# A change to a kernel

A Trainium2 kernel in raw Bass. Each change is traced through the code before it is run; then its result is given, and at the end why.

## The inputs

From the reference program:

~~~python
kernel_name = 'mk_adaln_ffn_d1_seqx_r2_032373'
_drawn_inputs = setup_inputs
def setup_inputs(seed: int=0):
    np.random.seed(seed)
    _w = jnp.asarray
    def _rec_inputs():
        import jax
        import jax.numpy as jnp
        _rk = jax.random.key(seed)
        x = -0.000125 + 0.9999 * jax.random.normal(jax.random.fold_in(_rk, 1), (2, 2048, 512), jnp.float32)
        _lenS = 2048 - jax.random.randint(jax.random.fold_in(_rk, 7), (2,), 0, max(1, 2048 // 4) + 1, jnp.int32)
        _lenS2 = 2048 - jax.random.randint(jax.random.fold_in(_rk, 8), (2,), 0, max(1, 2048 // 4) + 1, jnp.int32)
        cond_1024 = jax.random.uniform(jax.random.fold_in(_rk, 11), (2, 512), jnp.float32, 0.0, 0.999927)
        return (x, cond_1024)
    x, cond_1024 = _rec_inputs()
    def _L0_cond_setup():
        import jax, jax.numpy as jnp
        import numpy as np
        DT = 0.001
        key = jax.random.key(seed)
        k1, k2 = jax.random.split(key)
        inputs = jax.random.normal(k1, (16, 1024, 512), dtype=jnp.float32)
        initial_state = jax.random.uniform(k2, (16, 512), dtype=jnp.float32)
        return {'inputs': inputs, 'initial_state': initial_state}
    _L0_cond_all = _L0_cond_setup()
    _L0_cond_in = {k: v for k, v in _L0_cond_all.items() if k in ()}
    del _L0_cond_all
    def _L0_ffn_setup():
        import jax, jax.numpy as jnp
        import numpy as np
        B, S, D = (4, 1024, 512)
        N_EXPERTS, EXPERT_SIZE = (16, 128)
        WIDTH = N_EXPERTS * EXPERT_SIZE
        key = jax.random.key(seed)
        k_x, k_w1, k_w2, k_g = jax.random.split(key, 4)
        x = jax.random.normal(k_x, (B, S, D), dtype=jnp.float32)
        w1 = jax.random.normal(k_w1, (D, WIDTH), dtype=jnp.float32) / np.sqrt(D).astype(np.float32)
        b1 = jnp.zeros((WIDTH,), dtype=jnp.float32)
        w2 = jax.random.normal(k_w2, (WIDTH, D), dtype=jnp.float32) / np.sqrt(WIDTH).astype(np.float32)
        b2 = jnp.zeros((D,), dtype=jnp.float32)
        return {'x': x, 'w1': w1, 'b1': b1, 'w2': w2, 'b2': b2}
    _L0_ffn_all = _L0_ffn_setup()
    _L0_ffn_in = {k: v for k, v in _L0_ffn_all.items() if k in ('w1', 'b1', 'w2', 'b2')}
    del _L0_ffn_all
    return {'x': x, 'cond_1024': cond_1024, 'L0_ffn_w1': _L0_ffn_in['w1'], 'L0_ffn_b1': _L0_ffn_in['b1'], 'L0_ffn_w2': _L0_ffn_in['w2'], 'L0_ffn_b2': _L0_ffn_in['b2']}
def setup_inputs(seed=0):
    import zlib
    import numpy as np
    out = dict(_drawn_inputs(seed))
    spreads = {'L0_ffn_b1': (0.0, 0.8), 'L0_ffn_b2': (0.0, 0.8)}
    factors = {}
    for name, (base, spread) in spreads.items():
        noise = np.random.default_rng([zlib.crc32(name.encode()), seed]).standard_normal(out[name].shape)
        drawn = base * np.exp(spread * noise) if base else spread * noise
        out[name] = jnp.asarray(drawn.astype(out[name].dtype))
    for name, factor in factors.items():
        out[name] = (out[name] * factor).astype(out[name].dtype)
    return out
~~~

## The kernel

This version passes the check below. Parts that the changes do not touch are left out, as marked.

~~~python
from contextlib import ExitStack
import numpy as np
import concourse.bass as bass
from concourse import mybir
ALU = mybir.AluOpType
ACT = mybir.ActivationFunctionType
AXIS = mybir.AxisListType
F32 = mybir.dt.float32
BF16 = mybir.dt.bfloat16
I32 = mybir.dt.int32
P = 128
DT = 0.001
PER_DT = float(np.float32(1.0 / float(np.float32(DT))))
def spike_ffn(nc, x, x_turned, cond, cond_cols, w1, w_pairs, b1_cols, b2, out):
    B, S, D = x.shape
    F = w1.shape[1]
    BLK = S // P
    DC = D // P
    FC = F // P
    NE = B * DC
    ROWS = B * S
    XQ = 4
# ... lines 23 to 35 stand in the diff
    out_rows = out.rearrange("b s d -> (b s) d")
    x_rows = x.rearrange("b s d -> (b s) d")
# ... lines 38 to 40 left out
    with ExitStack() as ctx:
        def sb(name, shape, dt=F32):
            return ctx.enter_context(nc.sbuf_tensor(name, shape, dt))
        def sem(name):
            return ctx.enter_context(nc.semaphore(name))
        def psum(name):
# ... lines 47 to 53 stand in the diff
        under = [sb(f"under{b}", [P, DC, P]) for b in range(B)]
        idle_part = sb("idle_part", [P, D])
        idle_base = sb("idle_base", [P, D])
        idle_row = sb("idle_row", [P, D])
# ... lines 58 to 64 stand in the diff
        up_to = sb("up_to", [P, P])
        ones = sb("ones", [P, P])
# ... lines 67 to 80 left out
        part_i = sb("part_i", [P, 1], I32)
# ... lines 82 to 84 left out
        slot_name = sb("slot_name", [P, P])
        sixteen_i = sb("sixteen_i", [P, NE], I32)
        sixteen_f = sb("sixteen_f", [P, NE])
        blocks_under = sb("blocks_under", [P, NE])
# ... lines 89 to 91 left out
        valid = sb("valid", [P, NE])
# ... lines 93 to 96 left out
        under_16 = sb("under_16", [P, NE, BLK])
        tokens_under = sb("tokens_under", [P, NE])
# ... lines 99 to 108 stand in the diff
        from_general = sb("from_general", [P, 1], I32)
        general_x = sb("general_x", [P, D])
# ... lines 111 to 121 stand in the diff
        w2_sb = w_sb[:, :, 1, :]
# ... lines 123 to 129 stand in the diff
        own_after = again[:, 3, :]
        own_init = again[:, 4:6, :]
# ... lines 132 to 136 left out
        own_row = again[:, 11, :]
# ... lines 138 to 142 left out
        ps_turn = psum("ps_turn")
        ps_met = psum("ps_met")
        ps_small = psum("ps_small")
# ... lines 146 to 159 stand in the diff
        const_ready = sem("const_ready")
        ones_ready = sem("ones_ready")
        pool_step = sem("pool_step")
        dve_step = sem("dve_step")
# ... lines 164 to 170 left out
        table_rows_ready = sem("table_rows_ready")
# ... lines 172 to 177 left out
        idle_part_ready = sem("idle_part_ready")
        sixteen_listed = sem("sixteen_listed")
# ... lines 180 to 191 stand in the diff
        odd_ready = sem("odd_ready")
        checks_summed = sem("checks_summed")
        redo_ready = sem("redo_ready")
        strip_first_ready = sem("strip_first_ready")
        strips_summed = sem("strips_summed")
        strips_copied = sem("strips_copied")
        idle_summed = sem("idle_summed")
        idle_copied = sem("idle_copied")
# ... lines 200 to 206 stand in the diff
        row_ready = sem("row_ready")
        singles_scattered = sem("singles_scattered")
# ... lines 209 to 216 left out
        again_hidden_summed = sem("again_hidden_summed")
        again_hidden_ready = sem("again_hidden_ready")
        again_out_summed = sem("again_out_summed")
# ... lines 220 to 223 left out
        def over(ap, n):
            return ap.rearrange("p (t o) -> p t o", o=1).to_broadcast([P, ap.shape[1], n])
        def along(ap, m):
            return ap.rearrange("p (o k) -> p o k", o=1).to_broadcast([P, m, ap.shape[1]])
        def own(b):
            return slice(b * DC, (b + 1) * DC)
# ... lines 230 to 233 left out
        def _(sp):
# ... lines 235 to 258 left out
            load_x(14)
            load_x(15)
# ... lines 261 to 269 stand in the diff
            for b, q in ((0, 0), (0, 3), (0, 1), (0, 2), (1, 3), (1, 0), (1, 1), (1, 2)):
                store_idle(b, q)
            for b in range(B):
                sp.wait_ge(idle_stored[b], 16 * XQ)
            sp.wait_ge(singles_scattered, 16 * NE)
            sp.wait_ge(general_scattered, 16)
        @block.gpsimd
        def _(pool):
            steps = [0]
            def chain(ins):
                steps[0] += 1
                ins.then_inc(pool_step, 1)
                pool.wait_ge(pool_step, steps[0])
# ... lines 283 to 286 left out
            pool.iota(part_i[:, :], pattern=[[1, 1]], base=0, channel_multiplier=1).then_inc(const_ready, 1)
            pool.iota(slot_i[:, :], pattern=[[1, P]], base=1, channel_multiplier=0).then_inc(const_ready, 1)
            pool.iota(sixteen_i[:, :], pattern=[[P * P, NE]], base=0, channel_multiplier=P).then_inc(const_ready, 1)
            pool.affine_select(out=up_to[:, :], in_=ones[:, :], compare_op=ALU.is_ge, fill=0.0, base=0,
                               pattern=[[1, P]], channel_multiplier=-1).then_inc(const_ready, 1)
            pool.wait_ge(first_columns_ready, 1)
            pool.affine_select(out=ident[:, :], in_=ident[:, :], compare_op=ALU.not_equal, fill=1.0, base=0,
                               pattern=[[-1, P]], channel_multiplier=1).then_inc(const_ready, 1)
            pool.affine_select(out=upper[:, :], in_=ones[:, :], compare_op=ALU.is_gt, fill=0.0, base=0,
# ... lines 296 to 302 stand in the diff
                    col = b * DC + c
                    pool.indirect_dma_start(out=rates[:, col, :], out_offset=None, in_=x_sixteen,
                                            in_offset=bass.IndirectOffsetOnAxis(ap=sixteen_at[:, col:col + 1], axis=0)
# ... lines 306 to 310 left out
            def add_idle(b, begin, end):
                for t in range(begin, end):
# ... lines 313 to 326 stand in the diff
                    pool.wait_ge(general_listed, 1)
                    pool.indirect_dma_start(out=general_x[:, :], out_offset=None, in_=x_rows,
                                            in_offset=bass.IndirectOffsetOnAxis(ap=from_general[:, :], axis=0)
                                            ).then_inc(general_got, 16)
                pool.wait_ge(idle_stored[b], 16 * XQ)
                for c in range(DC):
                    col = b * DC + c
                    pool.wait_ge(table_rows_ready, c + 1)
                    add_row(to_single[:, col:col + 1], table_row[c])
            pool.wait_ge(redo_ready, 1)
            redo = redo_count(pool)
            pool.wait_ge(row_ready, 1)
            pool.indirect_dma_start(out=out_rows, out_offset=bass.IndirectOffsetOnAxis(ap=to_general[:, :], axis=0),
                                    in_=new_row, in_offset=None, bounds_check=last_row, oob_is_err=False
                                    ).then_inc(general_scattered, 16)
# ... lines 342 to 347 stand in the diff
                    with pool.Fori(1, redo) as tile:
                        pool.wait_ge(again_at_ready, tile + b * BLK)
                        pool.sem_inc(passed, 1)
                        pool.indirect_dma_start(out=own_x, out_offset=None, in_=x_rows,
                                                in_offset=bass.IndirectOffsetOnAxis(ap=own_at_i[:, :], axis=0)
                                                ).then_inc(again_got, 16)
                        pool.wait_ge(again_row_ready, tile + b * BLK)
                        pool.sem_inc(passed, 1)
# ... lines 356 to 364 left out
        def _(act):
            steps = [0]
            def chain(ins):
                steps[0] += 1
                ins.then_inc(act_step, 1)
                act.wait_ge(act_step, steps[0])
            act.dma_start(b1_col[:, :], b1_cols).then_inc(b1_in, 16)
            def table_chunk(m, part):
                act.wait_ge(w_in[m], 16)
                weights = table_hidden[:, m, part]
                chain(act.activation(weights, weights, ACT.Relu, bias=b1_col[:, m:m + 1], scale=PER_DT))
                act.activation(weights, weights, ACT.Identity, bias=minus_relu_b1[:, m:m + 1]).then_inc(table_hidden_ready, 1)
# ... lines 377 to 383 left out
            act.activation(relu_b1[:, :], b1_col[:, :], ACT.Relu).then_inc(relu_b1_ready, 1)
# ... lines 385 to 389 left out
            for m in range(2, FC):
                table_chunk(m, slice(0, D))
                if m == 6:
# ... lines 393 to 410 stand in the diff
                for b in range(B):
                    with act.Fori(1, redo) as tile:
                        act.wait_ge(again_spk_turned, tile + b * BLK)
                        act.activation(spk_t[:, :, :], ps_small[:, :].rearrange("p (c k) -> p c k", c=DC),
                                       ACT.Copy).then_inc(again_spk_copied, 1)
# ... lines 416 to 418 left out
                    act.sem_inc(passed, 1)
                act.sem_inc(passed, 1)
            act.sem_inc(passed, 1)
        @block.vector
        def _(dve):
            steps = [0]
            def chain(ins):
                steps[0] += 1
                ins.then_inc(dve_step, 1)
                dve.wait_ge(dve_step, steps[0])
            dve.memset(idle_part[:, :], 0.0).then_inc(idle_part_cleared, 1)
            chain(dve.memset(token_keep[:, :], 1.0))
            dve.memset(token_keep[:, :].rearrange("p (g k) -> p g k", k=BLK)[:, :, 0:1], 0.0)
# ... lines 432 to 437 stand in the diff
                dve.tensor_scalar(minus_relu_b1[:, :], b1_col[:, :], -1.0, 0.0, ALU.mult, ALU.min).then_inc(b1_ready, 1)
                dve.wait_ge(w_in[0], 16)
# ... lines 440 to 444 left out
            def idle_by_hand(m):
                if m == 0:
                    dve.wait_ge(relu_b1_ready, 1)
                    dve.wait_ge(b2_first_in, 16)
                dve.wait_ge(w_in[m] if m > 0 else w2_first_in, 16)
                step = dve.scalar_tensor_tensor(out=idle_part[:, :], in0=w2_sb[:, m, :], scalar=relu_b1[:, m:m + 1],
                                                in1=idle_part[:, :], op0=ALU.mult, op1=ALU.add)
                if m < BY_HAND - 1:
                    chain(step)
                else:
                    step.then_inc(idle_part_ready, 1)
            def rise_levels():
# ... lines 457 to 469 left out
                chain(dve.tensor_scalar(some[:, :], theta[:, 0, :], 0.0, None, ALU.is_gt))
            def names():
# ... lines 472 to 477 stand in the diff
                for h in range(begin, end):
                    dve.wait_ge(x_in[b][h], 16)
                    tokens = x_sb[b][:, h * TH:(h + 1) * TH, :]
                    if h == 0:
                        chain(dve.tensor_scalar(total_two[b][:, :, :], tokens, 0.0, None, ALU.max))
                    else:
                        chain(dve.scalar_tensor_tensor(out=total_two[b][:, :, :], in0=tokens, scalar=0.0,
                                                       in1=total_two[b][:, :, :], op0=ALU.max, op1=ALU.add))
                if end == XH:
                    dve.tensor_tensor(total[b][:, :], total_two[b][:, 0, :], total_two[b][:, 1, :], ALU.add).then_inc(
                        totals_ready, 1)
            def find_blocks(b):
# ... lines 490 to 493 left out
                dve.sem_inc(blocks_compared, 1)
                chain(dve.tensor_reduce(blocks_under[:, mine], under[b][:, :, :], AXIS.X, ALU.add))
                dve.scalar_tensor_tensor(out=sixteen_at[:, mine], in0=blocks_under[:, mine], scalar=float(P - 1),
                                         in1=sixteen_f[:, mine], op0=ALU.min, op1=ALU.add).then_inc(sixteen_listed, 1)
            def find_bases(b):
                mine = own(b)
                dve.wait_ge(sums_ready, b + 1)
                chain(dve.scalar_tensor_tensor(out=valid[:, mine], in0=blocks_under[:, mine], scalar=P - 0.5,
                                               in1=some[:, mine], op0=ALU.is_lt, op1=ALU.mult))
# ... lines 503 to 508 stand in the diff
            def find_tokens(b):
                mine = own(b)
# ... lines 511 to 513 left out
                chain(dve.tensor_tensor_scan(climb[:, mine, :].rearrange("p e t -> p (e t)"), token_keep[:, :], flat, 0.0,
                                             ALU.mult, ALU.add))
# ... lines 516 to 589 stand in the diff
                dve.wait_ge(idle_copied, 1)
                tokens = x_sb[b][:, begin:end, :]
                last = dve.tensor_tensor(tokens, tokens, along(ps_idle[:, :], end - begin), ALU.add)
                if end % TQ == 0:
                    last.then_inc(idle_added[b][end // TQ - 1], 1)
# ... lines 595 to 601 left out
            block_totals(0, 2, 4)
            idle_by_hand(3)
# ... lines 604 to 644 stand in the diff
            chain(dve.tensor_tensor(general_x[:, :], general_x[:, :], b2_row[:, :], ALU.add))
            dve.wait_ge(out_summed, 1)
            dve.tensor_tensor(new_row, ps_out[:, :], general_x[:, :], ALU.add).then_inc(row_ready, 1)
            def loop_chain(ins):
                ins.then_inc(loop_step, 1)
                dve.wait_ge(loop_step, 1)
                dve.sem_clear(loop_step)
# ... lines 652 to 655 left out
            def again_spikes(b, tile):
# ... lines 657 to 668 left out
                dve.sem_inc(again_spk_ready, 1)
                loop_chain(dve.tensor_copy(old_floor, own_floor))
# ... lines 671 to 677 stand in the diff
                loop_chain(dve.tensor_scalar(own_at[:, :], own_at[:, :], 1.0, None, ALU.add))
                loop_chain(dve.tensor_copy(own_at_i[:, :], own_at[:, :]))
            dve.wait_ge(redo_ready, 1)
# ... lines 681 to 704 left out
        def _(pe):
# ... lines 706 to 709 left out
            def table_part(m, begin, end):
                if m == 0 and end == 1:
                    pe.wait_ge(first_columns_ready, 1)
                else:
                    pe.wait_ge(table_hidden_ready, parts_ready(m, end))
                if m == 0:
                    pe.wait_ge(w2_first_in, 16)
                for c in range(begin, end):
                    last = pe.matmul(ps_table[c][:, :], table_hidden[:, m, c * P:(c + 1) * P], w2_sb[:, m, :],
                                     start=(m == 0), stop=(m == FC - 1))
                if end == DC:
                    last.then_inc(table_summed, 1)
            def table_chunk(m):
                table_part(m, 0, DC)
# ... lines 724 to 736 left out
            def join_strips():
                pe.wait_ge(strips_copied, 1)
                pe.wait_ge(strip_first_ready, 1)
                pe.matmul(ps_idle[:, :], strip_first[:, 0:1].to_broadcast([P, P]), idle_base[:, :],
                          start=True, stop=True).then_inc(idle_summed, 1)
            def sum_totals(b):
# ... lines 743 to 750 left out
                last.then_inc(totals_summed, 1)
            def spread_tokens(b):
                pe.wait_ge(token_ready, b + 1)
                if b == 0:
                    pe.wait_ge(const_ready, 5)
                else:
                    pe.wait_ge(sums_ready, B)
                for c in range(DC):
                    col = b * DC + c
                    last = pe.transpose(ps_spread[b][:, c * P:(c + 1) * P], token[:, col:col + 1].to_broadcast([P, P]), ident[:, :])
                last.then_inc(token_spread, 1)
# ... lines 762 to 797 stand in the diff
                pe.matmul(ps_small[:, 0:P], ones[:, :], ones[:, :], start=True, stop=True)
# ... lines 799 to 802 left out
            for m in range(2, 6):
                table_chunk(m)
# ... lines 805 to 843 stand in the diff
                    for c in range(DC):
                        last = pe.transpose(ps_met[:, c * P:(c + 1) * P], block_sum[:, b, c, 1:P + 1], ident[:, :])
                    last.then_inc(again_turned, 1)
                    with pe.Fori(1, redo) as tile:
                        pe.wait_ge(again_spk_ready, tile + b * BLK)
                        for c in range(DC):
                            last = pe.transpose(ps_small[:, c * P:(c + 1) * P], own_spk[:, c * P:(c + 1) * P], ident[:, :])
# ... lines 851 to 859 stand in the diff
def kernel(**inputs):
# ... lines 861 to 863 left out
    x, cond, w1, b1, w2, b2 = (np.asarray(inputs[n]) for n in (
        "x", "cond_1024", "L0_ffn_w1", "L0_ffn_b1", "L0_ffn_w2", "L0_ffn_b2"))
    B, S, D = x.shape
# ... lines 867 to 885 left out
~~~

## The check

Each version is built for the chip and then run in the instruction-level simulator with its race detector on. The run must end, and the outputs must be finite and agree with the reference within bounds. A version can fail by a data race, a semaphore race, a deadlock, NaN or inf, wrong values, a read of memory that it has not written, or a refusal by the build. The simulator fills memory that was never written with NaN and refuses most reads of bytes that still belong to an earlier tile.

## Change 1, to the kernel above

~~~diff
--- before.py
+++ after.py
@@ -23,13 +23,14 @@
     TQ = BLK // XQ
     XH = 8
     TH = BLK // XH
-    WQ = 4
     STRIP = 32
     STRIPS = P // STRIP
-    BY_HAND = 9
+    BY_HAND = 5
     WARM = 8
     FAR = 4.0 * ROWS
     NOT_FIRST = 1024.0
+    GROUPS = 2
+    NO_ROW = 128.0 * P
     assert BLK == 16 and D == 512 and B == 2 and F == 2048
     x_blk = x.rearrange("b (p t) d -> b p t d", t=BLK)
     out_blk = out.rearrange("b (p t) d -> b p t d", t=BLK)
@@ -47,7 +48,7 @@
             return ctx.enter_context(nc.psum_tensor(name, [P, 512], F32))
         x_sb = [sb(f"x_sb{b}", [P, BLK, D]) for b in range(B)]
         w_sb = sb("w_sb", [P, FC, 2, D])
-        w1_sb = sb("w1_sb", [P, DC, F])
+        spiking_rows = [sb(f"spiking_rows{g}", [P, F]) for g in range(GROUPS)]
         total_two = [sb(f"total_two{b}", [P, TH, D]) for b in range(B)]
         total = [sb(f"total{b}", [P, D]) for b in range(B)]
         block_sum = sb("block_sum", [P, B, DC, P + 1])
@@ -58,7 +59,10 @@
         b2_row = sb("b2_row", [P, D])
         weigh = sb("weigh", [P, 7 * P], BF16)
         same = sb("same", [P, D], BF16)
-        hot = sb("hot", [P, NE, P])
+        hot = sb("hot", [P, B, GROUPS, DC, P], BF16)
+        named = sb("named", [P, B, DC, 4], BF16)
+        first_keep = sb("first_keep", [P, GROUPS * DC])
+        others_turn = sb("others_turn", [P, P])
         spk_t = sb("spk_t", [P, DC, P])
         ident = sb("ident", [P, P])
         upper = sb("upper", [P, P])
@@ -99,10 +103,14 @@
         token = sb("token", [P, NE])
         met = sb("met", [P, NE])
         is_first = sb("is_first", [P, NE])
-        leads = sb("leads", [P, NE])
+        leads = sb("leads", [P, B, GROUPS, DC])
         single = sb("single", [P, NE])
-        leads_run = sb("leads_run", [P, NE])
-        slot = sb("slot", [P, NE])
+        leads_run = sb("leads_run", [P, B, GROUPS, DC])
+        slot = sb("slot", [P, B, GROUPS, DC])
+        row_of = sb("row_of", [P, B, GROUPS, 1])
+        row_at = sb("row_at", [P, B * GROUPS], I32)
+        token_parts = sb("token_parts", [P, GROUPS, 2])
+        row_token = sb("row_token", [P, GROUPS, 1])
         not_single = sb("not_single", [P, NE])
         to_single = sb("to_single", [P, NE], I32)
         none_far = sb("none_far", [P, 1])
@@ -111,11 +119,8 @@
         to_general = sb("to_general", [P, 1], I32)
         over_two = sb("over_two", [P, NE])
         under_zero = sb("under_zero", [P, NE])
-        checks = sb("checks", [P, 2])
-        slot_row = sb("slot_row", [P, 1])
-        slot_rows = sb("slot_rows", [P, B])
-        diagonal = sb("diagonal", [P, P])
-        crowd = sb("crowd", [P, 1])
+        checks = sb("checks", [P, GROUPS + 1])
+        failed = sb("failed", [P, GROUPS + 1])
         redo_f = sb("redo_f", [P, 1])
         redo_i = sb("redo_i", [P, 1], I32)
         table_hidden = w_sb[:, :, 0, :]
@@ -123,7 +128,9 @@
         hidden = [w_sb[:, m // 4, 0, m % 4 * P:(m % 4 + 1) * P] for m in range(FC)]
         table_row = [w_sb[:, 4 + c, 0, :] for c in range(DC)]
         new_row = w_sb[:, 8, 0, :]
+        slot_row = row_token[:, 0, :]
         again = x_sb[0]
+        again_w1 = x_sb[1]
         own_x = again[:, 0, :]
         own_run = again[:, 1, :]
         own_before = again[:, 2, :]
@@ -146,14 +153,19 @@
         ps_idle = psum("ps_idle")
         ps_table = [psum(f"ps_table{c}") for c in range(DC)]
         ps_spread = [ps_met, ps_turn]
-        ps_slots = ps_met
-        ps_hidden = [ps_turn, ps_small]
-        ps_out = ps_table[0]
-        ps_checks = ps_table[DC - 1]
+        ps_count = ps_small[:, 0:B * GROUPS].rearrange("p (b g) -> p b g", b=B)
+        ps_list = [bank[:, 8:8 + B * 4].rearrange("p (b v) -> p b v", b=B) for bank in (ps_small, ps_met)]
+        ps_tokens = ps_met[:, P:2 * P]
+        ps_hidden = [ps_turn, ps_met, ps_small]
+        HB = len(ps_hidden)
+        ps_out = ps_met
+        OUT_FREE = max(m for m in range(F // P) if m % HB == 1) + 1
+        ps_again_out = ps_table[0]
+        ps_checks = ps_table[DC - 1][:, 0:GROUPS + 1]
         x_in = [[sem(f"x_in{b}_{h}") for h in range(XH)] for b in range(B)]
         w_in = [sem(f"w_in{m}") for m in range(FC)]
         w2_first_in = sem("w2_first_in")
-        w1_in = [sem(f"w1_in{i}") for i in range(WQ)]
+        again_w1_in = sem("again_w1_in")
         start_in = sem("start_in")
         b1_in = sem("b1_in")
         b2_in = sem("b2_in")
@@ -180,12 +192,16 @@
         sixteen_got = [sem(f"sixteen_got{b}") for b in range(B)]
         token_ready = sem("token_ready")
         token_spread = sem("token_spread")
-        met_counted = sem("met_counted")
         leads_ready = sem("leads_ready")
         leads_before = sem("leads_before")
-        slot_ready = sem("slot_ready")
         hot_ready = sem("hot_ready")
-        slots_found = sem("slots_found")
+        lists_found = sem("lists_found")
+        rows_cleared = sem("rows_cleared")
+        rows_listed = sem("rows_listed")
+        rows_got = [sem(f"rows_got{g}") for g in range(GROUPS)]
+        row_tokens_ready = sem("row_tokens_ready")
+        row_tokens_spread = sem("row_tokens_spread")
+        others_ready = sem("others_ready")
         singles_listed = sem("singles_listed")
         general_listed = sem("general_listed")
         general_got = sem("general_got")
@@ -200,7 +216,6 @@
         reading_psum = sem("reading_psum")
         idle_added = [[sem(f"idle_added{b}_{q}") for q in range(XQ)] for b in range(B)]
         idle_stored = [sem(f"idle_stored{b}") for b in range(B)]
-        spk_ready = sem("spk_ready")
         hidden_summed = sem("hidden_summed")
         hidden_ready = sem("hidden_ready")
         out_summed = sem("out_summed")
@@ -261,9 +276,6 @@
             for m in range(11, FC):
                 load_pair(m)
             sp.dma_start(b2_row[:, :], b2.rearrange("(o d) -> o d", o=1).to_broadcast([P, D])).then_inc(b2_in, 16)
-            for i in range(WQ):
-                part = slice(i * (F // WQ), (i + 1) * (F // WQ))
-                sp.dma_start(w1_sb[:, :, part], w1.rearrange("(c p) f -> p c f", p=P)[:, :, part]).then_inc(w1_in[i], 16)
             def store_idle(b, q):
                 sp.wait_ge(idle_added[b][q], 1)
                 sp.dma_start(out_blk[b, :, piece(q), :], x_sb[b][:, piece(q), :]).then_inc(idle_stored[b], 16)
@@ -296,7 +308,10 @@
                                pattern=[[1, P]], channel_multiplier=-1).then_inc(const_ready, 1)
             pool.affine_select(out=weigh[:, :], in_=weigh[:, :], compare_op=ALU.is_gt, fill=1.0, base=3 * P,
                                pattern=[[-1, 7 * P]], channel_multiplier=1).then_inc(const_ready, 1)
+            for g in range(GROUPS):
+                pool.memset(spiking_rows[g][:, :], 0.0).then_inc(rows_cleared, 1)
             last_row = pool.to_reg(ROWS - 1)
+            last_channel = pool.to_reg(D - 1)
             for b in range(B):
                 pool.wait_ge(sixteen_listed, b + 1)
                 for c in range(DC):
@@ -313,14 +328,24 @@
                     last = pool.tensor_tensor(x_sb[b][:, t, :], x_sb[b][:, t, :], idle_row[:, :], ALU.add)
                     if t % TQ == TQ - 1:
                         last.then_inc(idle_added[b][t // TQ], 1)
+            def get_rows(b):
+                pool.wait_ge(rows_cleared, GROUPS)
+                for g in range(GROUPS):
+                    n = b * GROUPS + g
+                    pool.wait_ge(rows_listed, n + 1)
+                    if b > 0:
+                        pool.wait_ge(rows_got[g], 16 * b)
+                    pool.indirect_dma_start(out=spiking_rows[g][:, :], out_offset=None, in_=w1,
+                                            in_offset=bass.IndirectOffsetOnAxis(ap=row_at[:, n:n + 1], axis=0),
+                                            bounds_check=last_channel, oob_is_err=False).then_inc(rows_got[g], 16)
+            get_rows(0)
             pool.wait_ge(idle_copied, 1)
             pool.wait_ge(reading_psum, 1)
-            add_idle(0, 12, 14)
+            add_idle(0, 12, 13)
+            get_rows(1)
             pool.wait_ge(reading_psum, 2)
-            add_idle(0, 14, 16)
-            pool.wait_ge(reading_psum, 3)
+            add_idle(0, 13, 16)
             add_idle(1, 12, 16)
-            add_idle(1, 8, 12)
             pool.wait_ge(singles_listed, 1)
             for b in range(B):
                 if b == 1:
@@ -342,6 +367,8 @@
             with pool.If(redo > 1):
                 pool.wait_ge(singles_scattered, 16 * NE)
                 pool.wait_ge(general_scattered, 16)
+                pool.dma_start(again_w1[:, :, :].rearrange("p (c k) d -> p c (k d)", c=DC),
+                               w1.rearrange("(c p) f -> p c f", p=P)).then_inc(again_w1_in, 16)
                 pool.dma_start(own_init, cond.rearrange("(o b) d -> o b d", o=1).to_broadcast([P, B, D])).then_inc(
                     again_init_in, 16)
                 for b in range(B):
@@ -393,18 +420,19 @@
                     copy_sums(0)
                 if m == 11:
                     copy_sums(1)
-            act.wait_ge(strips_summed, 1)
-            act.activation(idle_base[:, :], ps_idle[:, :], ACT.Copy).then_inc(strips_copied, 1)
+                if m == FC - 2:
+                    act.wait_ge(strips_summed, 1)
+                    act.activation(idle_base[:, :], ps_idle[:, :], ACT.Copy).then_inc(strips_copied, 1)
             act.wait_ge(idle_summed, 1)
             act.activation(idle_row[:, :], ps_idle[:, :], ACT.Copy).then_inc(idle_copied, 1)
             def relu_hidden(m, summed, count, ready):
                 act.wait_ge(summed, count)
-                act.activation(hidden[m], ps_hidden[m % 2][:, 0:P], ACT.Relu,
+                act.activation(hidden[m], ps_hidden[m % HB][:, 0:P], ACT.Relu,
                                bias=b1_col[:, m:m + 1], scale=PER_DT).then_inc(ready, 1)
             for m in range(FC):
                 relu_hidden(m, hidden_summed, m + 1, hidden_ready)
-                if 1 <= m <= DC:
-                    act.activation(table_row[m - 1], ps_table[m - 1][:, :], ACT.Copy).then_inc(table_rows_ready, 1)
+            for c in range(DC):
+                act.activation(table_row[c], ps_table[c][:, :], ACT.Copy).then_inc(table_rows_ready, 1)
             act.wait_ge(redo_ready, 1)
             redo = redo_count(act)
             with act.If(redo > 1):
@@ -432,6 +460,8 @@
             for n in range(2):
                 dve.memset(goal[:, n, :], n + 1.0)
                 dve.memset(half_ulp[:, n, :], (n + 1.0) * 2.0 ** -25)
+            dve.memset(first_keep[:, 0:1], 0.0)
+            dve.memset(first_keep[:, 1:GROUPS * DC], 1.0)
             chain(dve.memset(block_sum[:, :, :, 0:1], 0.0))
             def first_columns():
                 dve.wait_ge(b1_in, 16)
@@ -472,6 +502,10 @@
                 dve.wait_ge(const_ready, 3)
                 chain(dve.tensor_copy(slot_name[:, :], slot_i[:, :]))
                 chain(dve.tensor_copy(sixteen_f[:, :], sixteen_i[:, :]))
+                dve.memset(first_keep[:, DC:DC + 1], 0.0)
+                for c in range(DC):
+                    dve.memset(named[:, :, c, 2:3], c - NO_ROW / P)
+                dve.tensor_copy(named[:, :, :, 3], part_i[:, :].rearrange("p (b c) -> p b c", b=1).to_broadcast([P, B, DC]))
                 chain(dve.tensor_scalar(strip_i[:, :], part_i[:, :], STRIP - 1, None, ALU.bitwise_and))
                 dve.tensor_scalar(strip_first[:, :], strip_i[:, :], 0.0, None, ALU.is_equal).then_inc(strip_first_ready, 1)
             def block_totals(b, begin, end):
@@ -503,6 +537,7 @@
                 chain(dve.scalar_tensor_tensor(out=under[b][:, :, :], in0=under[b][:, :, :], scalar=DT,
                                                in1=block_sum[:, b, :, 1:P + 1], op0=ALU.mult, op1=ALU.mult))
                 dve.tensor_scalar(far[:, mine], valid[:, mine], -FAR, FAR + 1.0 + b * S, ALU.mult, ALU.add)
+                dve.tensor_scalar(named[:, b, :, 0], blocks_under[:, mine], float(b * P), None, ALU.add)
                 chain(dve.tensor_reduce(sum_at[:, mine], under[b][:, :, :], AXIS.X, ALU.max))
                 chain(dve.scalar_tensor_tensor(out=token_base[:, mine], in0=blocks_under[:, mine], scalar=float(BLK),
                                                in1=far[:, mine], op0=ALU.mult, op1=ALU.add))
@@ -516,74 +551,91 @@
                 chain(dve.tensor_tensor(climb[:, mine, :], climb[:, mine, :], over(sum_at[:, mine], BLK), ALU.add))
                 chain(dve.tensor_tensor(under_16[:, mine, :], climb[:, mine, :], over(theta[:, 0, mine], BLK), ALU.is_lt))
                 chain(dve.tensor_reduce(tokens_under[:, mine], under_16[:, mine, :], AXIS.X, ALU.add))
+                dve.tensor_scalar(named[:, b, :, 1], tokens_under[:, mine], BLK - 1.0, 1.0, ALU.min, ALU.add)
                 chain(dve.scalar_tensor_tensor(out=token[:, mine], in0=tokens_under[:, mine], scalar=BLK - 1.0,
                                                in1=token_base[:, mine], op0=ALU.min, op1=ALU.add))
                 dve.sem_inc(token_ready, 1)
-            def count_met(b):
-                dve.wait_ge(token_spread, b + 1)
-                dve.wait_ge(const_ready, 7)
-                if b == B - 1:
-                    dve.sem_inc(reading_psum, 1)
-                for c in range(DC):
+            def count_met(b, begin, end):
+                if begin == 0:
+                    dve.wait_ge(token_spread, b + 1)
+                    dve.wait_ge(const_ready, 7)
+                    if b == B - 1:
+                        dve.sem_inc(reading_psum, 1)
+                for c in range(begin, end):
                     col = b * DC + c
                     chain(dve.scalar_tensor_tensor(out=same[:, :], in0=ps_spread[b][:, :], scalar=token[:, col:col + 1],
                                                    in1=weigh[:, (3 - c) * P:(7 - c) * P], op0=ALU.is_equal, op1=ALU.mult,
                                                    accum_out=met[:, col:col + 1]))
-                dve.sem_inc(met_counted, 1)
             def find_leads(b):
                 mine = own(b)
                 chain(dve.scalar_tensor_tensor(out=is_first[:, mine], in0=met[:, mine], scalar=NOT_FIRST - 0.5,
                                                in1=valid[:, mine], op0=ALU.is_lt, op1=ALU.mult))
-                chain(dve.scalar_tensor_tensor(out=leads[:, mine], in0=met[:, mine], scalar=1.5,
+                dve.tensor_tensor(leads[:, b, 1, :], valid[:, mine], is_first[:, mine], ALU.subtract).then_inc(dve_step, 1)
+                steps[0] += 1
+                chain(dve.scalar_tensor_tensor(out=leads[:, b, 0, :], in0=met[:, mine], scalar=1.5,
                                                in1=is_first[:, mine], op0=ALU.is_gt, op1=ALU.mult))
-                chain(dve.tensor_tensor_scan(leads_run[:, mine], ones[:, 0:DC], leads[:, mine], 0.0, ALU.mult, ALU.add))
+                chain(dve.tensor_tensor_scan(leads_run[:, b, :, :].rearrange("p g c -> p (g c)"), first_keep[:, :],
+                                             leads[:, b, :, :].rearrange("p g c -> p (g c)"), 0.0, ALU.mult, ALU.add))
                 dve.sem_inc(leads_ready, 1)
             def find_slots(b):
-                mine = own(b)
                 dve.wait_ge(leads_before, b + 1)
-                chain(dve.scalar_tensor_tensor(out=slot[:, mine], in0=leads_run[:, mine], scalar=ps_small[:, b:b + 1],
-                                               in1=leads[:, mine], op0=ALU.add, op1=ALU.mult))
-                chain(dve.tensor_tensor(hot[:, mine, :], over(slot[:, mine], P), along(slot_name[:, :], DC), ALU.is_equal))
-                dve.sem_inc(hot_ready, 1)
+                for g in range(GROUPS):
+                    dve.scalar_tensor_tensor(out=slot[:, b, g, :], in0=leads_run[:, b, g, :],
+                                             scalar=ps_count[:, b, g:g + 1], in1=leads[:, b, g, :],
+                                             op0=ALU.add, op1=ALU.mult).then_inc(dve_step, 1)
+                steps[0] += GROUPS
+                dve.wait_ge(dve_step, steps[0])
+                for g in range(GROUPS):
+                    dve.tensor_tensor(hot[:, b, g, :, :], over(slot[:, b, g, :], P), along(slot_name[:, :], DC),
+                                      ALU.is_equal).then_inc(hot_ready, 1)
+            def list_rows(b):
+                for g in range(GROUPS):
+                    n = b * GROUPS + g
+                    dve.wait_ge(lists_found, n + 1)
+                    chain(dve.tensor_scalar(row_of[:, b, g, :], ps_list[g][:, b, 2:3], float(P), NO_ROW, ALU.mult, ALU.add))
+                    dve.tensor_tensor(row_at[:, n:n + 1], row_of[:, b, g, :], ps_list[g][:, b, 3:4], ALU.add).then_inc(
+                        rows_listed, 1)
+            def find_row_tokens():
+                for g in range(GROUPS):
+                    dve.tensor_copy(token_parts[:, g, :], ps_list[g][:, 0, 0:2]).then_inc(dve_step, 1)
+                steps[0] += GROUPS
+                dve.wait_ge(dve_step, steps[0])
+                for g in range(GROUPS):
+                    dve.tensor_tensor(token_parts[:, g, :], token_parts[:, g, :], ps_list[g][:, 1, 0:2],
+                                      ALU.add).then_inc(dve_step, 1)
+                steps[0] += GROUPS
+                dve.wait_ge(dve_step, steps[0])
+                chain(dve.scalar_tensor_tensor(out=row_token[:, :, :], in0=token_parts[:, :, 0:1], scalar=float(BLK),
+                                               in1=token_parts[:, :, 1:2], op0=ALU.mult, op1=ALU.add))
+                dve.sem_inc(row_tokens_ready, 1)
+            def turn_others():
+                dve.wait_ge(row_tokens_spread, 1)
+                chain(dve.tensor_scalar(others_turn[:, :], ps_tokens, row_token[:, 1, :], None, ALU.is_equal))
+                dve.sem_inc(others_ready, 1)
             def list_singles():
-                chain(dve.tensor_tensor(single[:, :], is_first[:, :], leads[:, :], ALU.subtract))
+                chain(dve.tensor_tensor(single[:, :].rearrange("p (b c) -> p b c", b=B),
+                                        is_first[:, :].rearrange("p (b c) -> p b c", b=B), leads[:, :, 0, :], ALU.subtract))
                 chain(dve.tensor_scalar(not_single[:, :], single[:, :], -FAR, FAR - 1.0, ALU.mult, ALU.add))
                 dve.tensor_tensor(to_single[:, :], token[:, :], not_single[:, :], ALU.add).then_inc(singles_listed, 1)
-            def first_spikes():
-                dve.wait_ge(slots_found, 1)
-                chain(dve.tensor_tensor(spk_t[:, :, :], over(token[:, own(0)], P), along(ps_slots[:, 0:P], DC), ALU.is_equal))
-            def second_spikes():
-                dve.wait_ge(slots_found, 2)
-                for c in range(DC):
-                    last = dve.scalar_tensor_tensor(out=spk_t[:, c, :], in0=ps_slots[:, P:2 * P],
-                                                    scalar=token[:, DC + c:DC + c + 1], in1=spk_t[:, c, :],
-                                                    op0=ALU.is_equal, op1=ALU.add)
-                    if c < DC - 1:
-                        last.then_inc(dve_step, 1)
-                steps[0] += DC - 1
-                last.then_inc(spk_ready, 1)
             def find_odd():
                 dve.tensor_tensor(over_two[:, :].rearrange("p (b c) -> p b c", b=B), block_sum[:, :, :, P],
                                   theta_sum[:, 1, :].rearrange("p (b c) -> p b c", b=B), ALU.is_ge)
                 chain(dve.tensor_scalar(under_zero[:, :], start_c[:, :], 0.0, None, ALU.is_lt))
                 chain(dve.tensor_tensor(over_two[:, :], over_two[:, :], under_zero[:, :], ALU.add))
-                chain(dve.tensor_reduce(checks[:, 1:2], over_two[:, :], AXIS.X, ALU.add))
+                chain(dve.tensor_reduce(checks[:, GROUPS:GROUPS + 1], over_two[:, :], AXIS.X, ALU.add))
             def count_crowd():
-                chain(dve.tensor_tensor(checks[:, 0:1], leads_run[:, DC - 1:DC], leads_run[:, NE - 1:NE], ALU.add))
+                chain(dve.tensor_tensor(checks[:, 0:GROUPS], leads_run[:, 0, :, DC - 1], leads_run[:, 1, :, DC - 1], ALU.add))
                 dve.sem_inc(odd_ready, 1)
             def list_general():
-                for b in range(B):
-                    chain(dve.scalar_tensor_tensor(out=diagonal[:, :], in0=ps_slots[:, b * P:(b + 1) * P], scalar=1.0,
-                                                   in1=ident[:, :], op0=ALU.mult, op1=ALU.mult, accum_out=slot_rows[:, b:b + 1]))
-                chain(dve.tensor_tensor(slot_row[:, :], slot_rows[:, 0:1], slot_rows[:, 1:2], ALU.add))
-                chain(dve.tensor_scalar(none_far[:, :], slot_row[:, :], 0.5, FAR, ALU.is_lt, ALU.mult))
-                dve.tensor_scalar(from_general[:, :], slot_row[:, :], -1.0, 0.0, ALU.add, ALU.max)
-                dve.scalar_tensor_tensor(out=to_general[:, :], in0=slot_row[:, :], scalar=-1.0, in1=none_far[:, :],
+                chain(dve.tensor_scalar(none_far[:, :], slot_row, 0.5, FAR, ALU.is_lt, ALU.mult))
+                dve.tensor_scalar(from_general[:, :], slot_row, -1.0, 0.0, ALU.add, ALU.max)
+                dve.scalar_tensor_tensor(out=to_general[:, :], in0=slot_row, scalar=-1.0, in1=none_far[:, :],
                                          op0=ALU.add, op1=ALU.add).then_inc(general_listed, 1)
             def judge():
                 dve.wait_ge(checks_summed, 1)
-                chain(dve.tensor_scalar(crowd[:, :], ps_checks[:, 0:1], P + 0.5, None, ALU.is_gt))
-                chain(dve.tensor_tensor(redo_f[:, :], ps_checks[:, 1:2], crowd[:, :], ALU.add))
+                chain(dve.tensor_scalar(failed[:, 0:GROUPS], ps_checks[:, 0:GROUPS], P + 0.5, None, ALU.is_gt))
+                chain(dve.tensor_copy(failed[:, GROUPS:GROUPS + 1], ps_checks[:, GROUPS:GROUPS + 1]))
+                chain(dve.tensor_reduce(redo_f[:, :], failed[:, :], AXIS.X, ALU.add))
                 chain(dve.tensor_scalar(redo_f[:, :], redo_f[:, :], 0.5, float(BLK), ALU.is_gt, ALU.mult))
                 dve.tensor_scalar(redo_i[:, :], redo_f[:, :], 1.0, None, ALU.add).then_inc(redo_ready, 1)
             def add_idle(b, begin, end):
@@ -604,41 +656,39 @@
             block_totals(0, 4, 6)
             idle_by_hand(4)
             block_totals(0, 6, XH)
-            idle_by_hand(5)
             block_totals(1, 0, 1)
             find_blocks(0)
-            idle_by_hand(6)
-            block_totals(1, 1, 3)
-            idle_by_hand(7)
-            block_totals(1, 3, 5)
+            block_totals(1, 1, 4)
             find_bases(0)
-            block_totals(1, 5, 6)
-            idle_by_hand(8)
+            block_totals(1, 4, 6)
+            find_tokens(0)
             block_totals(1, 6, XH)
+            count_met(0, 0, 1)
             find_blocks(1)
-            find_tokens(0)
+            count_met(0, 1, DC)
+            find_leads(0)
             find_bases(1)
-            count_met(0)
-            find_leads(0)
-            dve.wait_ge(idle_copied, 1)
-            dve.sem_inc(reading_psum, 1)
-            add_idle(0, 0, 4)
+            find_slots(0)
             find_tokens(1)
-            find_slots(0)
-            count_met(1)
+            list_rows(0)
+            count_met(1, 0, DC)
             find_leads(1)
-            first_spikes()
+            add_idle(0, 0, 2)
             find_slots(1)
+            add_idle(0, 2, 4)
+            list_rows(1)
+            find_row_tokens()
+            find_odd()
+            count_crowd()
+            turn_others()
             dve.sem_inc(reading_psum, 1)
             add_idle(0, 4, 8)
-            second_spikes()
             add_idle(0, 8, 12)
             add_idle(1, 0, 4)
             add_idle(1, 4, 8)
+            add_idle(1, 8, 12)
             list_singles()
             list_general()
-            find_odd()
-            count_crowd()
             judge()
             dve.wait_ge(general_got, 16)
             dve.wait_ge(b2_in, 16)
@@ -671,7 +721,7 @@
                 loop_chain(dve.tensor_scalar(own_token[:, :], own_token[:, :], 1.0, None, ALU.add))
                 loop_chain(dve.tensor_scalar(is_last[:, :], own_token[:, :], BLK - 1.0, None, ALU.is_equal))
                 dve.wait_ge(again_out_summed, tile + b * BLK)
-                loop_chain(dve.tensor_tensor(own_row, ps_out[:, :], b2_row[:, :], ALU.add))
+                loop_chain(dve.tensor_tensor(own_row, ps_again_out[:, :], b2_row[:, :], ALU.add))
                 loop_chain(dve.tensor_tensor(own_row, own_row, own_x, ALU.add))
                 dve.sem_inc(again_row_ready, 1)
                 dve.wait_ge(again_scattered, tile * 16 + b * BLK * 16)
@@ -762,36 +812,49 @@
             def count_leads(b):
                 pe.wait_ge(leads_ready, b + 1)
                 pe.wait_ge(const_ready, 6)
-                last = pe.matmul(ps_small[:, b:b + 1], upper[:, :], leads_run[:, (b + 1) * DC - 1:(b + 1) * DC],
-                                 start=True, stop=(b == 0))
+                last = pe.matmul(ps_count[:, b, :], upper[:, :], leads_run[:, b, :, DC - 1], start=True, stop=(b == 0))
                 if b > 0:
-                    last = pe.matmul(ps_small[:, b:b + 1], ones[:, :], leads_run[:, DC - 1:DC], start=False, stop=True)
+                    last = pe.matmul(ps_count[:, b, :], ones[:, :], leads_run[:, 0, :, DC - 1], start=False, stop=True)
                 last.then_inc(leads_before, 1)
             def sum_checks():
                 pe.wait_ge(odd_ready, 1)
                 pe.wait_ge(table_rows_ready, DC)
-                pe.matmul(ps_checks[:, 0:2], ones[:, :], checks[:, :], start=True, stop=True).then_inc(checks_summed, 1)
-            def find_slots(b):
-                pe.wait_ge(hot_ready, b + 1)
-                if b == 0:
-                    pe.wait_ge(met_counted, 1)
-                for c in range(DC):
-                    col = b * DC + c
-                    last = pe.matmul(ps_slots[:, b * P:(b + 1) * P], token[:, col:col + 1].to_broadcast([P, P]),
-                                     hot[:, col, :], start=(c == 0), stop=(c == DC - 1))
-                last.then_inc(slots_found, 1)
-            def first_layer(ready, base):
+                pe.matmul(ps_checks, ones[:, :], checks[:, :], start=True, stop=True).then_inc(checks_summed, 1)
+            def list_rows(b):
+                for g in range(GROUPS):
+                    pe.wait_ge(hot_ready, b * GROUPS + g + 1)
+                    for c in range(DC):
+                        last = pe.matmul(ps_list[g][:, b, :], hot[:, b, g, c, :], named[:, b, c, :],
+                                         start=(c == 0), stop=(c == DC - 1))
+                    last.then_inc(lists_found, 1)
+            def spread_row_tokens():
+                pe.wait_ge(row_tokens_ready, 1)
+                pe.transpose(ps_tokens, slot_row.to_broadcast([P, P]), ident[:, :]).then_inc(row_tokens_spread, 1)
+            def first_layer():
+                pe.wait_ge(rows_got[0], 16 * B)
+                pe.wait_ge(rows_got[1], 16 * B)
+                pe.wait_ge(others_ready, 1)
                 for m in range(FC):
-                    if m >= 2:
-                        pe.wait_ge(ready, base + m - 1)
+                    if m >= HB:
+                        pe.wait_ge(hidden_ready, m - HB + 1)
+                    chunk = slice(m * P, (m + 1) * P)
+                    pe.matmul(ps_hidden[m % HB][:, 0:P], spiking_rows[0][:, chunk], ident[:, :], start=True, stop=False)
+                    pe.matmul(ps_hidden[m % HB][:, 0:P], spiking_rows[1][:, chunk], others_turn[:, :],
+                              start=False, stop=True).then_inc(hidden_summed, 1)
+            def again_first_layer(base):
+                for m in range(FC):
+                    if m >= HB:
+                        pe.wait_ge(again_hidden_ready, base + m - HB + 1)
                     for c in range(DC):
-                        last = pe.matmul(ps_hidden[m % 2][:, 0:P], w1_sb[:, c, m * P:(m + 1) * P],
+                        last = pe.matmul(ps_hidden[m % HB][:, 0:P], again_w1[:, c * DC + m // 4, m % 4 * P:(m % 4 + 1) * P],
                                          spk_t[:, c, :], start=(c == 0), stop=(c == DC - 1))
-                    yield last
-            def second_layer(ready, base):
+                    last.then_inc(again_hidden_summed, 1)
+            def second_layer(to, ready, base):
                 for m in range(FC):
-                    pe.wait_ge(ready, base + m + 1)
-                    last = pe.matmul(ps_out[:, :], hidden[m], w2_sb[:, m, :], start=(m == 0), stop=(m == FC - 1))
+                    if m == FC // 2 and to is ps_out:
+                        sum_checks()
+                    pe.wait_ge(ready, base + (max(m + 1, OUT_FREE) if to is ps_out else m + 1))
+                    last = pe.matmul(to[:, :], hidden[m], w2_sb[:, m, :], start=(m == 0), stop=(m == FC - 1))
                 return last
             pe.wait_ge(ones_ready, 1)
             for _ in range(WARM):
@@ -805,39 +868,37 @@
             sum_totals(0)
             for m in range(6, 9):
                 table_chunk(m)
+            add_strips(0, 4)
             table_chunk(9)
-            table_part(10, 0, 3)
+            spread_tokens(0)
+            table_part(10, 0, 1)
             sum_totals(1)
-            table_part(10, 3, DC)
-            table_chunk(11)
-            spread_tokens(0)
-            add_strips(0, FC - BY_HAND + 1)
+            table_part(10, 1, DC)
+            add_strips(4, 8)
+            table_part(11, 0, 3)
+            add_strips(8, FC - BY_HAND + 1)
+            count_leads(0)
+            table_part(11, 3, DC)
+            join_strips()
             table_part(12, 0, 1)
-            join_strips()
-            table_part(12, 1, 3)
-            count_leads(0)
-            table_part(12, 3, DC)
-            table_part(13, 0, 3)
+            list_rows(0)
+            table_part(12, 1, 2)
             spread_tokens(1)
-            table_part(13, 3, DC)
-            find_slots(0)
-            table_part(14, 0, 3)
+            table_part(12, 2, DC)
+            table_part(13, 0, DC)
             count_leads(1)
-            table_part(14, 3, DC)
+            table_part(14, 0, 2)
+            list_rows(1)
+            table_part(14, 2, DC)
+            spread_row_tokens()
             table_part(15, 0, 1)
-            find_slots(1)
             table_part(15, 1, DC)
-            pe.wait_ge(spk_ready, 1)
-            for i in range(WQ):
-                pe.wait_ge(w1_in[i], 16)
-            for last in first_layer(hidden_ready, 0):
-                last.then_inc(hidden_summed, 1)
-            sum_checks()
-            second_layer(hidden_ready, 0).then_inc(out_summed, 1)
-            pe.wait_ge(redo_ready, 1)
+            first_layer()
+            second_layer(ps_out, hidden_ready, 0).then_inc(out_summed, 1)
             redo = redo_count(pe)
             with pe.If(redo > 1):
                 pe.wait_ge(row_ready, 1)
+                pe.wait_ge(again_w1_in, 16)
                 for b in range(B):
                     for c in range(DC):
                         pe.transpose(ps_turn[:, c * P:(c + 1) * P], block_sum[:, b, c, 0:P], ident[:, :])
@@ -851,9 +912,8 @@
                         last.then_inc(again_spk_turned, 1)
                         pe.wait_ge(again_spk_copied, tile + b * BLK)
                         base = tile * FC + (b * BLK * FC - FC)
-                        for last in first_layer(again_hidden_ready, base):
-                            last.then_inc(again_hidden_summed, 1)
-                        second_layer(again_hidden_ready, base).then_inc(again_out_summed, 1)
+                        again_first_layer(base)
+                        second_layer(ps_again_out, again_hidden_ready, base).then_inc(again_out_summed, 1)
                     pe.sem_inc(passed, 1)
                 pe.sem_inc(passed, 1)
             pe.sem_inc(passed, 1)
~~~

### Trace

1. Hunks in order.
- Constants: `WQ` goes, `BY_HAND` 9→5, `GROUPS = 2`, `NO_ROW = 16384`.
- SBUF: `w1_sb` (32 KiB a partition) becomes two `spiking_rows` (16 KiB); `hot` is bf16 `[P,2,2,4,P]`; `named`, `first_keep`, `others_turn`, `row_of`, `row_at`, `token_parts`, `row_token`, `failed` are new; `slot_row` and `again_w1 = x_sb[1]` are views.
- PSUM: `ps_count` and `ps_list[0]` sit in `ps_small`; `ps_list[1]`, `ps_tokens` and `ps_out` in `ps_met`; `ps_hidden` has three banks.
- Semaphores: `w1_in`, `spk_ready`, `met_counted`, `slot_ready`, `slots_found` go; `lists_found`, `rows_cleared`, `rows_listed`, `rows_got`, `row_tokens_*`, `others_ready`, `again_w1_in` come.
- SP loses the w1 load. Pool clears rows and gathers them. ACT moves the strip copy to m = 14 and the table rows after the hidden loop. DVE gets new listing helpers and order. PE gets a new first layer, `sum_checks` inside `second_layer`, a new order, and loses several waits.

2. Space: −32 + 16 KiB, `hot` unchanged at 4096 bytes, `total` buffers unchanged, and the small additions (`others_turn` 512 bytes) are tiny. SBUF use shrinks.

3. Are the bf16 names exact? `named[..,2]` is c − 128, so −128..−125. Column 3 is a partition, at most 127. Column 0 is block + 128·b, at most 256. Column 1 is at most 16. All fit eight significant bits. An occupied slot gives (c−128)·128 + 16384 + p = c·128 + p; an empty slot gives 16384, beyond `last_channel` = 511, so the gather skips it and the memset zeros stay. The row numbers come out right.

4. Is `row_token` the token? `token` is min(tokens,15) + 16·block + 1 + 2048·b; 16·(block + 128b) + min + 1 is equal. `others_turn[p, j]` compares group 1's token on p with group 0's token j. Empty pairs 0 = 0 match, but those rows of `spiking_rows[1]` are zero, so they add nothing.

5. Scan: `first_keep` is memset 0 at column 0, 1 at 1..7, then 0 at column 4 in `names()`, giving 0,1,1,1,0,1,1,1. The groups run separately. `leads[:, b, 1, :]` and group 0 both increment `dve_step`, and the chain waits for both counts before the scan reads them.

6. Banks in `ps_met`. `spread_tokens(0)` writes; `count_met(0)` reads; `list_rows(0)` on PE waits `hot_ready`, incremented after those DVE reads. `spread_row_tokens` waits `row_tokens_ready`, after DVE's reads of both lists. `first_layer` waits `others_ready`, after the `ps_tokens` read. Hidden m = 1, 4, 7, 10, 13 use this bank; `OUT_FREE` = 13 + 1 = 14, so the first `ps_out` matmul waits `hidden_ready` ≥ 14 and the m = 13 read is done. This closes.

7. `ps_small`: `count_leads(1)` waits `leads_ready` 2, which DVE increments after `list_rows(0)` in its stream. Its `start=True` clears bits only, and the b = 0 groups are already closed. Hidden m = 2 comes after `others_ready`. In `ps_turn`, `count_met(1)` is past before m = 0.

8. Accumulation in `first_layer`: start on `spiking_rows[0]`, then add `spiking_rows[1]` in the same bank. From m = 3 the wait is `hidden_ready` ≥ m − 2, the release of the bank used three chunks earlier. Last, m = 15 waits 13, so m = 12's read is over.

9. Could the new order deadlock? PE `spread_tokens(0)` needs DVE `find_tokens(0)`, printed before `count_met(0,0,1)`; `find_blocks(1)` follows it. ACT's strip copy at m = 14 needs `add_strips(8, 12)`, which PE issues before `join_strips` and after chunks ACT has already prepared. Pool `get_rows(0)` needs `list_rows(0)`, and DVE meets no Pool wait in between in the printed lines beyond the sixteen rows, which Pool issued earlier. `reading_psum` reaches 1 in `count_met(1)` and 2 after `turn_others`; Pool waits 1 and 2. No cycle appears.

10. `rows_got[g]`: the second gather waits 16 first, so the counts are 16 and 32 with one DMA in flight; PE waits 32. The memsets finish before gathers through `rows_cleared` 2. `idle_added[0][3]` is still incremented at t = 15.

11. `sum_checks` runs at m = 8 of the output layer. ACT increments `table_rows_ready` four times after its hidden loop, which depends on `first_layer` only. `ps_checks` overwrites `ps_table[3]` after those reads. DVE's `judge` then sees `checks_summed`. This also ends.

12. The removed waits on PE: `spk_ready` and `w1_in` are replaced by `rows_got` and `others_ready`. The third is `pe.wait_ge(redo_ready, 1)`, directly before `redo = redo_count(pe)`. Is it replaced? After the change the stream is `second_layer(ps_out, hidden_ready, 0).then_inc(out_summed, 1)` and then `redo_count(pe)`. ACT and Pool keep `wait_ge(redo_ready, 1)` directly before their `redo_count`, and DVE keeps one too, so the helper is not printed as the place for it; its body is left out.

13. What does `redo_count` depend on? `redo_i` is written by `dve.tensor_scalar(redo_i[:, :], ...).then_inc(redo_ready, 1)` in `judge`, after `dve.wait_ge(checks_summed, 1)`. PE itself increments `checks_summed` at m = 8, so the write lies after that matmul. From m = 8 to 15 PE waits only `hidden_ready`, an ACT semaphore, whose 16 counts precede `table_rows_ready` and thus precede the checks. No later PE wait before `redo_count(pe)` comes from DVE. `pe.wait_ge(row_ready, 1)` stands inside the `If`, after the value was already used.

14. So PE's read of `redo_i` and DVE's write to it have no ordering in either direction. The Trainium skill's overview says engines run their own streams and synchronize only through semaphores. Eight output matmuls may give DVE time, but DVE also has its idle additions to finish before `judge`. An early read could meet NaN-filled bytes; a late one gets 1 and skips the branch. Either timing leaves the pair unordered.

15. Weighing: the arithmetic, banks and counts close. The unordered pair on `redo_i` exists on every schedule, while a read of unwritten bytes needs DVE to be late. A hidden wait inside `redo_count` is the only rescue, and the other three engines' explicit waits speak against it. The forecast is a data race on `redo_i`, with a read of unwritten memory as second choice.

Verdict before the run: it fails with a data race (chance of passing: 10 in 100).

### Result

The version read memory that it had not written, or went out of bounds.

~~~text
RuntimeError: Attempt to read data for sbuf tensor redo_i (id: 87) accessed memory that's uninitialized
~~~

## Trying a fix

Steps 12 to 14 already found this fault: the message names `redo_i`, the tensor that `redo_count(pe)` reads once `pe.wait_ge(redo_ready, 1)` is gone. A repair must order PE's read after the write in `judge`; restoring that one wait directly before the read does so, as on the other engines.

~~~diff
--- before.py
+++ after.py
@@ -896,4 +896,5 @@
             first_layer()
             second_layer(ps_out, hidden_ready, 0).then_inc(out_summed, 1)
+            pe.wait_ge(redo_ready, 1)
             redo = redo_count(pe)
             with pe.If(redo > 1):
~~~

`redo_ready` is incremented by the instruction that writes `redo_i`, so PE reads it afterwards. The wait cannot close a cycle: `judge` needs `checks_summed`, which PE issues at m = 8, and `general_got` lies beyond it. No count changes. The remaining risk is a second fault that the stopped run hid, in the new row gathers, the shared banks or the listing of groups; the trace found those closed. Chance of passing: 82 in 100.

The patched version passed the check.

The run confirms that the missing wait was the fault and that no second fault stops this check; the patched version was not run on a chip. The patch cures the fault: the write that increments `redo_ready` now comes before PE's read. It gives up only PE's freedom to reach `redo_count(pe)` before `judge` ends. The other hunks ran only together, and ACT, Pool and DVE keep their own waits. The body of `redo_count` is left out; that it reads `redo_i` with no wait of its own is inferred from the message and from the patch that passed.

## Why change 1 failed

An increment attached to the writing instruction, and waited for by the reader itself or through a chain of waits, orders a read on another engine. The Trainium skill's overview says engines synchronize only through semaphores. Before the change, PE's own wait for `redo_ready` protected the read.

Without it, nothing that PE waits for between the checks matmul and `redo_count(pe)` comes from DVE, so the order is missing on a chip too. Stale bytes could pick the wrong branch; a value above 1, where the true one is 1, would hold PE at `again_w1_in`, which Pool would not raise (not run).

The trace in hindsight. Step 15 went wrong in its ranking, and with it the verdict: that "a read of unwritten bytes needs DVE to be late" is true, but late was the likely case. Step 14's "Eight output matmuls may give DVE time" leaned on the time of the matmuls, which need not delay the sequencer; the Trainium skill's PSUM page says that the sequencer waits only for dispatch of earlier instructions. Step 13 already showed that the `hidden_ready` waits are met by then, while `judge` has four chained operations and then the write after `checks_summed`. `redo_i` has no earlier printed writer, so an early read meets unwritten bytes at the read itself. The read of unwritten memory should have ranked above the data race.

Step 12 also counts the removed PE waits short: `pe.wait_ge(met_counted, 1)` went as well. It is covered, since `hot_ready` follows both `count_met` calls for b = 0 in DVE's stream. The race of step 14 is the same fault, and the patched version lacks it.

Step 9 passes over a printed Pool wait on DVE's way to `list_rows(0)`: `dve.wait_ge(const_ready, 7)` in `count_met`. Pool issues the instructions that raise it before `get_rows(0)`, so it closes no cycle.

To carry over. When a rewrite of one engine's stream drops a wait before a value read from another engine's SBUF write, look for any earlier writer of those bytes. If there is none and the reader's remaining waits are already met, rank a read of unwritten memory first.
